# A change to a kernel

A Trainium2 kernel in raw Bass. Each change is traced through the code before it is run; then its result is given, and at the end why.

## The inputs

The reference program's inputs, by name, type and shape:

~~~text
x: float32 [8, 256, 128]
ctx_1024: float32 [8, 512, 128]
g_xattn: float32 [1]
g_ffn: float32 [1]
L0_xattn_ln_gamma: float32 [128]
L0_xattn_ln_beta: float32 [128]
L0_xattn_w_q: float32 [128, 1024]
L0_xattn_w_kv: float32 [128, 2048]
L0_xattn_w_out: float32 [1024, 128]
L0_xattn_b_out: float32 [128]
L0_xattn_gate: float32 [1]
L0_ffn_gate_w: float32 [128, 8]
L0_ffn_w1: float32 [8, 128, 512]
L0_ffn_w2: float32 [8, 512, 128]
~~~

## The kernel

This version passes the check below. Parts that the changes do not touch are left out, as marked.

~~~python
from contextlib import ExitStack
import concourse.bass as bass
from concourse import mybir
F32 = mybir.dt.float32
F32R = mybir.dt.float32r
F16 = mybir.dt.float16
BF16 = mybir.dt.bfloat16
U32 = mybir.dt.uint32
ALU = mybir.AluOpType
ACT = mybir.ActivationFunctionType
AX = mybir.AxisListType
P = 128
def gated_block(nc, x, ctx_1024, g_xattn, g_ffn, ln_gamma, ln_beta, w_q, w_kv, w_out, b_out, gate,
                gate_w, w1, w2, out):
    B, SQ, D = x.shape
    SK = ctx_1024.shape[1]
    INNER = w_q.shape[1]
    DH = 64
    H = INNER // DH
    PAIRS = H // 2
    QT = SQ // P
    KT = SK // P
    TT = B * QT
    E, _, F = w1.shape
    FT = F // P
    CAP = 160
    SLOTS = E * CAP
    ST_TILES = SLOTS // P
    SCALE = float(DH) ** -0.5
    EPS = 1e-5
    KQ = SK + SQ
    BQ, BK, AK, AQ = 0, SQ, KQ, KQ + SK
    STW = 2 * KQ
    H_QLO, H_KHI, H_QHI, H_KLO, H_QHI2 = 0, SQ, SQ + SK, 2 * SQ + SK, 2 * KQ
    HLW = 2 * KQ + SQ
    LIFT = 0.875
    BUFS = 4
    DROPPED = 4096.0
    xe_dram = nc.dram_tensor("expert_rows_in", (SLOTS, D), F32).ap()
    ye_dram = nc.dram_tensor("expert_rows_out", (SLOTS, D), F32).ap()
    with ExitStack() as ctx:
        def sb(name, shape, dt):
            return ctx.enter_context(nc.sbuf_tensor(name, shape, dt))
        def pb(name, shape, dt=F32):
            return ctx.enter_context(nc.psum_tensor(name, shape, dt))
        def sem(name):
            return ctx.enter_context(nc.semaphore(name))
# ... lines 48 to 54 left out
        w_lo = sb("w_lo", [P, 3 * INNER], F32R)
        wo = sb("wo", [P, PAIRS, D], F32)
        bo = sb("bo", [1, D], F32)
        ones1 = sb("ones1", [1, P], F32)
        X1 = sb("X1", [P, TT, D], F32)
        ctx_raw = sb("ctx_raw", [P, KT, D], F32)
        cT_hi = sb("cT_hi", [P, SK], F32R)
        cT_lo = sb("cT_lo", [P, SK], F32R)
        HL = sb("HL", [P, 2, HLW], F32R)
        ST = sb("ST", [P, BUFS, 2, STW], F32R)
        VH = sb("VH", [P, KT, H, DH + 2], F16)
        VL = sb("VL", [P, KT, H, DH], F16)
        P32 = sb("P32", [P, 2, KT * SQ], F32)
        PARTS = sb("PARTS", [P, 2, 2, 2, KT * SQ], F16)
        PHI, PLO = PARTS[:, 0], PARTS[:, 1]
        parts32 = PARTS[:].rearrange("p a b h n -> p (a b h n)").bitcast(F32)
        wraw = parts32[:, 0:3 * INNER]
        MX = sb("MX", [P, 2, 2, QT], F32)
        MROW = sb("MROW", [2, 2, 2, SQ], F32R)
        rden = sb("rden", [P, 2, 2 * QT], F32)
        O = sb("O", [P, QT, INNER], F32)
        OT = sb("OT", [P, QT * PAIRS, P], F32)
# ... lines 77 to 98 left out
        with ExitStack() as early:
            xT_hi = early.enter_context(nc.sbuf_tensor("xT_hi", [P, TT * P], F32R))
            xT_lo = early.enter_context(nc.sbuf_tensor("xT_lo", [P, TT * P], F32R))
# ... lines 102 to 159 left out
        v_hi_done = sem("v_hi_done")
        v_lo_done = sem("v_lo_done")
        pv_done = sem("pv_done")
        rden_done = sem("rden_done")
        norm_done = sem("norm_done")
        ot_psum = sem("ot_psum")
        ot_done = sem("ot_done")
        proj_psum = sem("proj_psum")
# ... lines 168 to 192 left out
        gathered = sem("gathered")
        final_done = sem("final_done")
        out_done = sem("out_done")
        x_t = x.rearrange("b (t p) d -> p (b t) d", p=P)
        out_t = out.rearrange("b (t p) d -> p (b t) d", p=P)
        ctx_t = ctx_1024.rearrange("b (t p) d -> b p t d", p=P)
        def slots(b):
            for hp in range(PAIRS):
                yield b * PAIRS + hp, hp
        def is_last(b):
            return isinstance(b, int) and b == B - 1
        def is_first(b):
            return isinstance(b, int) and b == 0
        def each_batch(eng, body):
            body(0)
            with eng.Fori(1, B - 1) as b:
                body(b)
            body(B - 1)
        def stack_value(b, hp):
            return b * (64 * PAIRS // BUFS) + 64 * (hp // BUFS + 1)
        def mrow_value(b, hp):
            return b * (32 * PAIRS // 2) + 32 * (hp // 2 + 1)
        def next_pair(b, hp, k):
            return (b, hp + k) if hp + k < PAIRS else (b + 1, hp + k - PAIRS)
        block = ctx.enter_context(nc.Block())
        @block.sync
        def _(sp):
            sp.dma_start(X1[:], x_t).then_inc(x_in, 16)
            sp.dma_start(ctx_raw[:], ctx_t[0]).then_inc(ctx_in, 16)
            sp.dma_start(wraw[:, 0:INNER], w_q).then_inc(w_in, 16)
            sp.dma_start(wraw[:, INNER:3 * INNER], w_kv).then_inc(w_in, 16)
            sp.dma_start(gamma[:], ln_gamma.rearrange("(p o) -> p o", o=1)).then_inc(small_in, 16)
# ... lines 225 to 227 left out
            sp.dma_start(bo[:], b_out.rearrange("(o n) -> o n", o=1)).then_inc(wo_in, 16)
            sp.dma_start(wo[:], w_out.rearrange("(c p) n -> p c n", p=P)).then_inc(wo_in, 16)
            sp.dma_start(gw[:], gate_w).then_inc(exp_w_in, 16)
            sp.dma_start(w1s[:], w1.rearrange("e d f -> d e f")).then_inc(exp_w_in, 16)
            sp.wait_ge(zeros_done, 1)
            sp.dma_start(xe_dram.rearrange("(p t) d -> p (t d)", p=P), zeros[:, 0:SLOTS]).then_inc(zeros_out, 16)
            def stacks(b, hp):
                j = b * PAIRS + hp
                buf, par = hp % BUFS, hp % 2
                sp.wait_ge(kq_lo_done, 2 * j + 2)
                sp.wait_ge(kq_hi_done, 2 * j + 2)
                if not (is_first(b) and hp < BUFS):
                    sp.wait_ge(score_psum, 4 * j - 4 * (BUFS - 1))
                for h in range(2):
                    parts = HL[64 * h:64 * h + 64, par, :].bitcast(F32)
                    both = bass.AP(parts.tensor, parts.offset, [parts.ap[0], [SQ, 2], [1, KQ]])
                    sp.dma_start(ST[0:64, buf, h, :].bitcast(F32).rearrange("p (g n) -> p g n", g=2), both)\
                      .then_inc(stack_in[buf], 16)
                    sp.dma_start(ST[64:128, buf, h, AK:STW].bitcast(F32), parts[:, H_KLO:H_KLO + KQ])\
                      .then_inc(stack_in[buf], 16)
            def max_rows(b, hp):
                j = b * PAIRS + hp
                buf, par = hp % BUFS, hp % 2
                sp.wait_ge(mrow_lo_done, j + 1)
                for r in range(2):
                    dst = ST[64 + r:65 + r, buf, :, BQ:BK]
                    sp.dma_start(dst.bitcast(F32), MROW[:, par, r, :].bitcast(F32)).then_inc(mrow_in[par], 16)
            sp.wait_ge(stack_consts, 4)
            stacks(0, 0)
            stacks(0, 1)
            max_rows(0, 0)
            def batch(b):
                for j, hp in slots(b):
                    if hp == 0 and not is_last(b):
                        sp.wait_ge(ctxt_psum, b + 1)
                        sp.dma_start(ctx_raw[:], ctx_t[b + 1]).then_inc(ctx_in, 16)
                    if not (is_last(b) and hp + 2 >= PAIRS):
                        stacks(*next_pair(b, hp, 2))
                    if not (is_last(b) and hp + 1 >= PAIRS):
                        max_rows(*next_pair(b, hp, 1))
            each_batch(sp, batch)
            sp.wait_ge(kq_psum, B * PAIRS)
            sp.dma_start(w2s[:], w2.rearrange("e (c p) d -> p e c d", p=P)).then_inc(w2_in, 16)
            sp.wait_ge(scattered, 16 * TT)
            sp.dma_start(xe, xe_dram.rearrange("(t p) d -> p t d", p=P)).then_inc(xe_in, 16)
            sp.wait_ge(yrow_done, 3)
            sp.dma_start(ye_dram.rearrange("(t p) d -> p t d", p=P), yrows).then_inc(ye_out, 16)
            sp.wait_ge(final_done, TT)
            sp.dma_start(out_t, X1[:]).then_inc(out_done, 16)
            sp.wait_ge(out_done, 16)
        @block.gpsimd
        def _(pool):
# ... lines 280 to 295 left out
            def batch(b):
                for j, hp in slots(b):
                    for h in range(2):
                        par = hp % 2
                        pool.wait_ge(exp_done, 4 * j + 2 * h + 2)
                        pool.wait_ge(phi0_done if h == 0 else phi1_done, j + 1)
                        if not (is_first(b) and hp < 2):
                            pool.wait_ge(pv_done, 2 * j - 4 + h + 1)
                        pool.tensor_tensor(PLO[:, par, h, :], P32[:, h, :], PHI[:, par, h, :],
                                           ALU.subtract).then_inc(plo_done, 1)
# ... lines 306 to 313 left out
            for t in range(TT):
                pool.indirect_dma_start(out=xe_dram, out_offset=bass.IndirectOffsetOnAxis(slot[:, t:t + 1], 0),
                                        in_=tok[:, t, :], in_offset=None, bounds_check=SLOTS - 1,
                                        oob_is_err=False).then_inc(scattered, 16)
            pool.wait_ge(ye_out, 16)
            pool.wait_ge(fetch_zero, 1)
            for t in range(TT):
                pool.indirect_dma_start(out=fetched[:, t, :], out_offset=None, in_=ye_dram,
                                        in_offset=bass.IndirectOffsetOnAxis(slot[:, t:t + 1], 0),
                                        bounds_check=SLOTS - 1, oob_is_err=False).then_inc(gathered, 16)
        @block.scalar
        def _(act):
# ... lines 326 to 340 left out
            def ctxt_hi(b):
                act.wait_ge(ctxt_psum, b + 1)
                act.activation(cT_hi[:], psX[:], ACT.Copy).then_inc(ctxt_hi_done, 1)
            def kq_hi(b, hp):
                j = b * PAIRS + hp
                act.wait_ge(kq_psum, j + 1)
                if not (is_first(b) and hp < 2):
                    pb_, php = (b, hp - 2) if hp >= 2 else (b - 1, hp - 2 + PAIRS)
                    act.wait_ge(stack_in[php % BUFS], stack_value(pb_, php))
                act.activation(HL[:, hp % 2, H_KHI:H_KHI + KQ], psKQ[:, 0:KQ], ACT.Copy).then_inc(kq_hi_done, 1)
                act.activation(HL[:, hp % 2, H_QHI2:H_QHI2 + SQ], psKQ[:, SK:KQ], ACT.Copy).then_inc(kq_hi_done, 1)
            def v_hi(b, half, kt):
                n = b * 2 * KT + half * KT + kt
                act.wait_ge(v_psum, n + 1)
                act.activation(VH[:, kt, 8 * half:8 * half + 8, 0:DH],
                               psX[:].rearrange("p (h d) -> p h d", d=DH), ACT.Copy).then_inc(v_hi_done, 1)
            def ot_copy(b, i):
                act.wait_ge(ot_psum, b * 4 + i + 1)
                if not (is_first(b)):
                    act.wait_ge(proj_psum, b)
                act.activation(OT[:, 4 * i:4 * i + 4, :], psX[:].rearrange("p (t c) -> p t c", c=P),
                               ACT.Copy).then_inc(ot_done, 1)
            def exps(j, c, first_pairs):
                h = c // 2
                act.wait_ge(score_psum, 4 * j + c + 1)
                if not (first_pairs):
                    act.wait_ge(plo_done, 2 * j - 2 + h + 1)
                act.activation(P32[:, h, 512 * (c % 2):512 * (c % 2) + 512], psS[c % 2][:], ACT.Exp,
                               scale=SCALE).then_inc(exp_done, 1)
            ctxt_hi(0)
            kq_hi(0, 0)
            kq_hi(0, 1)
            for kt in range(KT):
                v_hi(0, 0, kt)
            act.wait_ge(xt_lo_done, TT // 4)
            def batch(b):
                for j, hp in slots(b):
                    start = is_first(b) and hp == 0
                    exps(j, 0, start)
                    exps(j, 1, start)
                    exps(j, 2, start)
                    if not (is_last(b) and hp + 2 >= PAIRS):
                        kq_hi(*next_pair(b, hp, 2))
                    exps(j, 3, start)
                    act.wait_ge(exp_done, 4 * j + 4)
                    if not (is_first(b) and hp < 2):
                        act.wait_ge(pv_done, 2 * j - 2)
                    act.activation(PHI[:, hp % 2, 1, :], P32[:, 1, :], ACT.Copy).then_inc(phi1_done, 1)
                    if hp == 1 and not is_first(b):
                        for i in range(4):
                            ot_copy(b - 1, i)
                    if hp in (3, 4):
                        for kt in (2 * hp - 6, 2 * hp - 5):
                            v_hi(b, 1, kt)
                    if hp == 5 and not is_last(b):
                        ctxt_hi(b + 1)
                    if hp in (6, 7) and not is_last(b):
                        for kt in (2 * hp - 12, 2 * hp - 11):
                            v_hi(b + 1, 0, kt)
            each_batch(act, batch)
            for i in range(4):
                ot_copy(B - 1, i)
            for i in range(TT // 4):
                act.wait_ge(tokt_psum, i + 1)
                act.activation(tT[:, 512 * i:512 * i + 512], psS[i % 2][:], ACT.Copy).then_inc(tokt_done, 1)
            act.wait_ge(route, 2)
            act.activation(lexp[:], cand[:], ACT.Exp).then_inc(lexp_done, 1)
            for i in range(3):
# ... lines 409 to 419 left out
        def _(dve):
# ... lines 421 to 423 left out
            dve.memset(hot_padded[:, 0:TT, :], 0.0).then_inc(stack_consts, 1)
            def normalise(n, dst):
                for t in range(TT):
                    dve.bn_stats(stats[:, t, :], X1[:, t, :]).then_inc(stats_done, 1)
                for t in range(TT):
                    dve.wait_ge(stats_done, TT * n + t + 1)
                    dve.bn_aggr(mv[:, t, :], stats[:, t, :]).then_inc(mv_done, 1)
                dve.wait_ge(mv_done, TT * n + TT)
            dve.wait_ge(x_in, 16)
            normalise(0, None)
            dve.tensor_scalar(vv[:], mv[:, :, 1], 1.0 + EPS, EPS * EPS, ALU.mult, ALU.add).then_inc(vv_done, 1)
            dve.wait_ge(rstd_done, 1)
            for t in range(TT):
                dve.tensor_scalar(OT[:, t, :], X1[:, t, :], mv[:, t, 0:1], rstd[:, t:t + 1], ALU.subtract,
                                  ALU.mult).then_inc(xn_done, 1)
            for c in range(3):
# ... lines 440 to 449 left out
            def ctxt_lo(b):
                dve.wait_ge(ctxt_hi_done, b + 1)
                dve.tensor_tensor(cT_lo[:], psX[:], cT_hi[:].bitcast(F32), ALU.subtract).then_inc(ctxt_lo_done, 1)
            def kq_lo(b, hp):
                j = b * PAIRS + hp
                dve.wait_ge(kq_hi_done, 2 * j + 2)
                hl = HL[:, hp % 2, :]
                dve.tensor_tensor(hl[:, H_KLO:H_KLO + SK], psKQ[:, 0:SK],
                                  hl[:, H_KHI:H_KHI + SK].bitcast(F32), ALU.subtract).then_inc(kq_lo_done, 1)
                dve.tensor_tensor(hl[:, H_QLO:H_QLO + SQ], psKQ[:, SK:KQ],
                                  hl[:, H_QHI:H_QHI + SQ].bitcast(F32), ALU.subtract).then_inc(kq_lo_done, 1)
            def v_lo(b, half, kt):
                n = b * 2 * KT + half * KT + kt
                dve.wait_ge(v_hi_done, n + 1)
                dve.tensor_tensor(VL[:, kt, 8 * half:8 * half + 8, :], psX[:].rearrange("p (h d) -> p h d", d=DH),
                                  VH[:, kt, 8 * half:8 * half + 8, 0:DH], ALU.subtract).then_inc(v_lo_done, 1)
            def row_max(b, hp, h):
                j = b * PAIRS + hp
                dve.wait_ge(smax_psum, 2 * j + h + 1)
                if not (is_first(b) and hp < 2):
                    dve.wait_ge(mt_psum, j - 1)
                dve.tensor_reduce(MX[:, hp % 2, h, :], psM[:], AX.X, ALU.max).then_inc(max_done, 1)
            def max_row(b, hp):
                j = b * PAIRS + hp
                par = hp % 2
                dve.wait_ge(mt_psum, j + 1)
                if not (is_first(b) and hp < 2):
                    pb_, php = (b, hp - 2) if hp >= 2 else (b - 1, hp - 2 + PAIRS)
                    dve.wait_ge(mrow_in[par], mrow_value(pb_, php))
                dve.tensor_scalar(MROW[:, par, 0, :], psX[0:2, 0:SQ], -1.0, None, ALU.mult).then_inc(mrow_hi_done, 1)
                dve.wait_ge(mrow_hi_done, j + 1)
                dve.scalar_tensor_tensor(out=MROW[:, par, 1, :], in0=psX[0:2, 0:SQ], scalar=-1.0,
                                         in1=MROW[:, par, 0, :].bitcast(F32), op0=ALU.mult, op1=ALU.subtract)\
                   .then_inc(mrow_lo_done, 1)
            def normalise_heads(b, hp, start_of_all):
                j = b * PAIRS + hp
                sums = psO[:, 0:2 * QT * (DH + 1)].rearrange("p (g d) -> p g d", d=DH + 1)
                dve.wait_ge(pv_done, 2 * j + 2)
                dve.reciprocal(rden[:, hp % 2, :], sums[:, :, DH]).then_inc(rden_done, 1)
                dve.wait_ge(rden_done, j + 1)
                if hp == 0 and not start_of_all:
                    dve.wait_ge(ot_psum, b * 4)
                if start_of_all:
                    dve.wait_ge(zeros_out, 16)
                o = O[:, :, P * hp:P * hp + P].rearrange("p q (h d) -> p h q d", h=2)
                dve.tensor_tensor(o, sums[:, :, 0:DH].rearrange("p (h q) d -> p h q d", h=2),
                                  rden[:, hp % 2, :].rearrange("p (h q) -> p h q", h=2).unsqueeze(3)
                                  .to_broadcast([P, 2, QT, DH]), ALU.mult).then_inc(norm_done, 1)
            def add_attention(b):
                dve.wait_ge(proj_psum, b + 1)
                xs = X1[:, bass.ds(b * QT, QT), :]
                dve.scalar_tensor_tensor(out=xs, in0=psX[:, 0:QT * D].rearrange("p (q d) -> p q d", q=QT),
                                         scalar=gscale[:, 0:1], in1=xs, op0=ALU.mult, op1=ALU.add).then_inc(x1_done, 1)
            ctxt_lo(0)
            kq_lo(0, 0)
            kq_lo(0, 1)
            for kt in range(KT):
                v_lo(0, 0, kt)
            row_max(0, 0, 0)
            row_max(0, 0, 1)
            max_row(0, 0)
            dve.wait_ge(gscale_done, 1)
            def batch(b):
                for j, hp in slots(b):
                    more1 = not (is_last(b) and hp + 1 >= PAIRS)
                    if more1:
                        row_max(*next_pair(b, hp, 1), 0)
                        row_max(*next_pair(b, hp, 1), 1)
                    dve.wait_ge(exp_done, 4 * j + 2)
                    if not (is_first(b) and hp < 2):
                        dve.wait_ge(pv_done, 2 * j - 3)
                    dve.tensor_copy(PHI[:, hp % 2, 0, :], P32[:, 0, :]).then_inc(phi0_done, 1)
                    if not (is_last(b) and hp + 2 >= PAIRS):
                        kq_lo(*next_pair(b, hp, 2))
                    if more1:
                        max_row(*next_pair(b, hp, 1))
                    if not (is_first(b) and hp == 0):
                        pb_, php = (b, hp - 1) if hp >= 1 else (b - 1, PAIRS - 1)
                        normalise_heads(pb_, php, is_first(b) and hp == 1)
                    if hp == 2 and not is_first(b):
                        add_attention(b - 1)
                    if hp in (3, 4):
                        for kt in (2 * hp - 6, 2 * hp - 5):
                            v_lo(b, 1, kt)
                    if hp == 5 and not is_last(b):
                        ctxt_lo(b + 1)
                    if hp in (6, 7) and not is_last(b):
                        for kt in (2 * hp - 12, 2 * hp - 11):
                            v_lo(b + 1, 0, kt)
            each_batch(dve, batch)
            normalise_heads(B - 1, PAIRS - 1, False)
            add_attention(B - 1)
            dve.wait_ge(x1_done, B)
            normalise(1, None)
            dve.tensor_scalar(vv[:], mv[:, :, 1], EPS, None, ALU.add).then_inc(vv_done, 1)
            dve.wait_ge(rstd_done, 2)
            for t in range(TT):
                dve.tensor_scalar(tok[:, t, :], X1[:, t, :], mv[:, t, 0:1], rstd[:, t:t + 1], ALU.subtract,
                                  ALU.mult).then_inc(tok_done, 1)
            def wide(a):
                return a.unsqueeze(2).to_broadcast([P, TT, E])
            step = [0]
            def then(ins):
                step[0] += 1
                ins.then_inc(route, 1)
                dve.wait_ge(route, step[0])
# ... lines 556 to 566 left out
            then(dve.reciprocal(prob[:], lmax[:]))
            then(dve.tensor_scalar(prob[:], prob[:], tgates[:, 2:3], None, ALU.mult))
            dve.wait_ge(pos_psum, 1)
            then(dve.tensor_tensor(pose[:], psO[:, 0:TT * E].rearrange("p (t e) -> p t e", e=E), hot, ALU.mult))
# ... lines 571 to 588 left out
        def _(pe):
            def matmul3(dst, hi_l, lo_l, hi_r, lo_r):
                pe.matmul(dst, hi_l, hi_r, start=True, stop=False)
                pe.matmul(dst, hi_l, lo_r, start=False, stop=False)
                return pe.matmul(dst, lo_l, hi_r, start=False, stop=True)
            x_free = [None]
            def wait_x(free_when):
                if x_free[0]:
                    pe.wait_ge(*x_free[0])
                x_free[0] = free_when
            def ctx_transposes(b):
                pe.wait_ge(ctx_in, 16 * b + 16)
                wait_x((ctxt_lo_done, b + 1))
                for kt in range(KT):
                    last = pe.transpose(psX[:, P * kt:P * kt + P], ctx_raw[:, kt, :], ident[:])
                last.then_inc(ctxt_psum, 1)
            def kq_project(b, hp):
                j = b * PAIRS + hp
                if not (is_first(b) and hp == 0):
                    pe.wait_ge(kq_lo_done, 2 * j)
                if hp == 0:
                    pe.wait_ge(ctxt_lo_done, b + 1)
                k_cols = slice(INNER + P * hp, INNER + P * hp + P)
                q_cols = slice(P * hp, P * hp + P)
                xs = bass.ds(b * SQ, SQ)
                matmul3(psKQ[:, 0:SK], w_hi[:, k_cols], w_lo[:, k_cols], cT_hi[:], cT_lo[:])
                matmul3(psKQ[:, SK:KQ], w_hi[:, q_cols], w_lo[:, q_cols], xT_hi[:, xs], xT_lo[:, xs])\
                    .then_inc(kq_psum, 1)
            def v_project(b, half, kt):
                wait_x((v_lo_done, b * 2 * KT + half * KT + kt + 1))
                pe.wait_ge(ctxt_lo_done, b + 1)
                cs = slice(P * kt, P * kt + P)
                ws = slice(2 * INNER + 512 * half, 2 * INNER + 512 * half + 512)
                matmul3(psX[:], cT_hi[:, cs], cT_lo[:, cs], w_hi[:, ws], w_lo[:, ws]).then_inc(v_psum, 1)
            def max_scores(b, hp, h):
                j = b * PAIRS + hp
                buf = hp % BUFS
                if h == 0:
                    pe.wait_ge(stack_in[buf], stack_value(b, hp))
                if not (is_first(b) and hp == 0 and h == 0):
                    pe.wait_ge(max_done, 2 * j + h)
                for qt in range(QT):
                    last = pe.matmul(psM[:, qt, :], ST[:, buf, h, AQ + P * qt:AQ + P * qt + P],
                                     ST[:, buf, h, AK:AQ], start=True, stop=True)
                last.then_inc(smax_psum, 1)
            def max_transpose(b, hp):
                j = b * PAIRS + hp
                pe.wait_ge(max_done, 2 * j + 2)
                wait_x((mrow_lo_done, j + 1))
                for qt in range(QT):
                    last = pe.transpose(psX[0:2, P * qt:P * qt + P], MX[:, hp % 2, :, qt], ident[:])
                last.then_inc(mt_psum, 1)
            def scores(b, hp, c):
                j = b * PAIRS + hp
                buf, h = hp % BUFS, c // 2
                if c == 0:
                    pe.wait_ge(mrow_in[hp % 2], mrow_value(b, hp))
                if not (is_first(b) and hp == 0 and c < 2):
                    pe.wait_ge(exp_done, 4 * j + c - 1)
                for i in range(2):
                    kt = 2 * (c % 2) + i
                    dst = psS[c % 2][:, SQ * i:SQ * i + SQ]
                    pe.matmul(dst, ST[:, buf, h, AK + P * kt:AK + P * kt + P], ST[:, buf, h, AQ:STW], start=True, stop=False)
                    last = pe.matmul(dst, ST[:, buf, h, BK + P * kt:BK + P * kt + P], ST[:, buf, h, BQ:BK],
                                     start=False, stop=True)
                last.then_inc(score_psum, 1)
            def values(b, hp, h):
                j = b * PAIRS + hp
                par, head = hp % 2, 2 * hp + h
                pe.wait_ge(plo_done, 2 * j + h + 1)
                if h == 0:
                    if not (is_first(b) and hp == 0):
                        pe.wait_ge(norm_done, j)
                    if hp % 4 == 0:
                        pe.wait_ge(v_lo_done, b * 2 * KT + KT * (hp // 4 + 1))
                for qt in range(QT):
                    g = (h * QT + qt) * (DH + 1)
                    for kt in range(KT):
                        cs = slice(SQ * kt + P * qt, SQ * kt + P * qt + P)
                        phi, plo = PHI[:, par, h, cs], PLO[:, par, h, cs]
                        first_, last_ = kt == 0, kt == KT - 1
                        pe.matmul(psO[:, g:g + DH + 1], phi, VH[:, kt, head, 0:DH + 1], start=first_, stop=False)
                        pe.matmul(psO[:, g:g + DH], phi, VL[:, kt, head, :], start=False, stop=False)
                        last = pe.matmul(psO[:, g:g + DH + 1], plo, VH[:, kt, head, 0:DH + 1], start=False,
                                         stop=last_)
                last.then_inc(pv_done, 1)
            def o_transposes(b, i):
                wait_x((ot_done, b * 4 + i + 1))
                if i == 0:
                    pe.wait_ge(norm_done, b * PAIRS + PAIRS)
                for n in range(4):
                    qt, pair = divmod(4 * i + n, PAIRS)
                    last = pe.transpose(psX[:, P * n:P * n + P], O[:, qt, P * pair:P * pair + P], ident[:])
                last.then_inc(ot_psum, 1)
            def project(b):
                wait_x((x1_done, b + 1))
                pe.wait_ge(ot_done, b * 4 + 4)
                for qt in range(QT):
                    dst = psX[:, D * qt:D * qt + D]
                    pe.matmul(dst, ones1[:], bo[:], start=True, stop=False)
                    for pair in range(PAIRS):
                        last = pe.matmul(dst, OT[:, qt * PAIRS + pair, :], wo[:, pair, :], start=False,
                                         stop=(pair == PAIRS - 1))
                last.then_inc(proj_psum, 1)
            pe.wait_ge(ident_ready, 1)
            for i in range(TT // 4):
                wait_x((xt_f32, i + 1))
                for n in range(4):
                    pe.wait_ge(xn_done, 4 * i + n + 1)
                    last = pe.transpose(psX[:, P * n:P * n + P], OT[:, 4 * i + n, :], ident[:])
                last.then_inc(xt_psum, 1)
            ctx_transposes(0)
            pe.wait_ge(w_lo_done, 3)
            pe.wait_ge(xt_lo_done, TT // 4)
            kq_project(0, 0)
            kq_project(0, 1)
            pe.wait_ge(stack_consts, 4)
            for kt in range(KT):
                v_project(0, 0, kt)
            max_scores(0, 0, 0)
            max_scores(0, 0, 1)
            max_transpose(0, 0)
            pe.wait_ge(wo_in, 32)
            def batch(b):
                if not is_first(b):
                    x_free[0] = (v_lo_done, b * 2 * KT + KT)
                for j, hp in slots(b):
                    more1 = not (is_last(b) and hp + 1 >= PAIRS)
                    more2 = not (is_last(b) and hp + 2 >= PAIRS)
                    older = not (is_first(b) and hp == 0)
                    prev = (b, hp - 1) if hp >= 1 else (b - 1, PAIRS - 1)
                    if more1:
                        max_scores(*next_pair(b, hp, 1), 0)
                    scores(b, hp, 0)
                    scores(b, hp, 1)
                    if older:
                        values(*prev, 0)
                    if more1:
                        max_scores(*next_pair(b, hp, 1), 1)
                    scores(b, hp, 2)
                    if more2:
                        kq_project(*next_pair(b, hp, 2))
                    if more1:
                        max_transpose(*next_pair(b, hp, 1))
                    scores(b, hp, 3)
                    if older:
                        values(*prev, 1)
                    if hp == 1 and not is_first(b):
                        for i in range(4):
                            o_transposes(b - 1, i)
                    if hp == 2 and not is_first(b):
                        project(b - 1)
                    if hp in (3, 4):
                        for kt in (2 * hp - 6, 2 * hp - 5):
                            v_project(b, 1, kt)
                    if hp == 5 and not is_last(b):
                        ctx_transposes(b + 1)
                    if hp in (6, 7) and not is_last(b):
                        for kt in (2 * hp - 12, 2 * hp - 11):
                            v_project(b + 1, 0, kt)
                if is_last(b):
                    values(b, PAIRS - 1, 0)
                    values(b, PAIRS - 1, 1)
                    for i in range(4):
                        o_transposes(b, i)
                    project(b)
            each_batch(pe, batch)
            for i in range(TT // 4):
                if i >= 2:
                    pe.wait_ge(tokt_done, i - 1)
                for n in range(4):
                    pe.wait_ge(tok_done, 4 * i + n + 1)
                    last = pe.transpose(psS[i % 2][:, P * n:P * n + P], tok[:, 4 * i + n, :], ident[:])
                last.then_inc(tokt_psum, 1)
            pe.wait_ge(tokt_done, TT // 4)
            pe.wait_ge(exp_w_in, 32)
            for t in range(TT):
                last = pe.matmul(psX[:, E * t:E * t + E], tT[:, P * t:P * t + P], gw[:], start=True, stop=True)
            last.then_inc(logit_psum, 1)
            pe.wait_ge(route, 5)
            pe.wait_ge(pool_consts, 3)
            hots = hot_padded[:].rearrange("p t e -> p (t e)")
            pe.matmul(psO[:, 0:TT * E], tri[:], hots[:, TT * E:2 * TT * E], start=True, stop=False)
            for s in range(1, TT):
                last = pe.matmul(psO[:, 0:TT * E], ones_bf[:], hots[:, (TT - s) * E:(2 * TT - s) * E],
                                 start=False, stop=(s == TT - 1))
            last.then_inc(pos_psum, 1)
            pe.wait_ge(xe_in, 16)
            for i in range(3):
                if i == 2:
                    pe.wait_ge(xet_done, 1)
                for n in range(min(4, ST_TILES - 4 * i)):
                    last = pe.transpose(psS[i % 2][:, P * n:P * n + P], xe[:, 4 * i + n, :], ident[:])
                last.then_inc(xet_psum, 1)
            pe.wait_ge(xet_done, 3)
            pe.wait_ge(w2_in, 16)
            def up(e):
                for i in range(2):
                    if e:
                        pe.wait_ge(h_done, 2 * e - 1 + i)
                    for f in (2 * i, 2 * i + 1):
                        last = pe.matmul(psM[:, i, (f % 2) * CAP:(f % 2) * CAP + CAP], w1s[:, e, P * f:P * f + P],
                                         xeT[:, e * CAP:(e + 1) * CAP], start=True, stop=True)
                    last.then_inc(h_psum, 1)
            def down(e):
                pe.wait_ge(h_done, 2 * e + 2)
                if e >= 2:
                    pe.wait_ge(y_done, e - 1)
                for f in range(FT):
                    last = pe.matmul([psO, psX][e % 2][:, 0:CAP], w2s[:, e, f, :], hT[:, e % 2, f, :],
                                     start=(f == 0), stop=(f == FT - 1))
                last.then_inc(y_psum, 1)
            for e in range(E):
                up(e)
# ... lines 803 to 806 left out
            for i in range(3):
                if i == 2:
                    pe.wait_ge(yrow_done, 1)
                for n in range(min(4, ST_TILES - 4 * i)):
                    s = 4 * i + n
                    last = pe.transpose(psS[i % 2][:, P * n:P * n + P], yT[:, P * s:P * s + P], ident[:])
                last.then_inc(yrow_psum, 1)
_INS = ['x', 'ctx_1024', 'g_xattn', 'g_ffn', 'L0_xattn_ln_gamma', 'L0_xattn_ln_beta', 'L0_xattn_w_q',
        'L0_xattn_w_kv', 'L0_xattn_w_out', 'L0_xattn_b_out', 'L0_xattn_gate', 'L0_ffn_gate_w',
        'L0_ffn_w1', 'L0_ffn_w2']
_OUTS = [((8, 256, 128), 'float32')]
def kernel(**inputs):
# ... lines 819 to 824 left out
    for name in _INS:
        a = _np.ascontiguousarray(inputs[name])
        arrays[f"in_{name}_dram"] = a
        args[name] = nc.dram_tensor(f"in_{name}_dram", a.shape, _mybir.dt.from_np(a.dtype), kind="ExternalInput").ap()
    for i, (shape, dtype) in enumerate(_OUTS):
        dt = _mybir.dt.from_np(_np.dtype(dtype))
        out = nc.dram_tensor(f"out_{i}_dram", shape, dt, kind="ExternalOutput").ap()
# ... lines 832 to 838 left out
~~~

## The check

Each version is built for the chip and then run in the instruction-level simulator with its race detector on. The run must end, and the outputs must be finite and agree with the reference within bounds. A version can fail by a data race, a semaphore race, a deadlock, NaN or inf, wrong values, a read of memory that it has not written, or a refusal by the build. The simulator fills memory that was never written with NaN and refuses most reads of bytes that still belong to an earlier tile. The race detector takes semaphore waits and drains, with what follows from them, as order. Queue order serves between TensorE's matmuls and transposes, except in the row-tile case below; on another engine it does not order a compute instruction's write after an earlier compute instruction's read, whatever the distance. It also counts as data races, when nothing orders them, two engines on one PSUM bank and 32-partition quadrant, reads included; two matmuls from different row tiles of one tiling mode into one bank and quadrant; and two Pool instructions in which different Q7 cores both read or both write the same 16 partitions, the cores being counted from each operand's start partition. A wait on an engine's compute instruction covers its earlier compute instructions. Most reads of SBUF or PSUM bytes last written under another tensor's name are refused, padding included.

## Change 1, to the kernel above

~~~diff
--- before.py
+++ after.py
@@ -34,7 +34,8 @@
     H_QLO, H_KHI, H_QHI, H_KLO, H_QHI2 = 0, SQ, SQ + SK, 2 * SQ + SK, 2 * KQ
     HLW = 2 * KQ + SQ
     LIFT = 0.875
-    BUFS = 4
+    AHEAD = 3
+    BUFS = AHEAD + 1
     DROPPED = 4096.0
     xe_dram = nc.dram_tensor("expert_rows_in", (SLOTS, D), F32).ap()
     ye_dram = nc.dram_tensor("expert_rows_out", (SLOTS, D), F32).ap()
@@ -199,6 +200,8 @@
         def slots(b):
             for hp in range(PAIRS):
                 yield b * PAIRS + hp, hp
+        def back(b, hp, k):
+            return (b, hp - k) if hp >= k else (b - 1, hp - k + PAIRS)
         def is_last(b):
             return isinstance(b, int) and b == B - 1
         def is_first(b):
@@ -212,6 +215,15 @@
             return b * (64 * PAIRS // BUFS) + 64 * (hp // BUFS + 1)
         def mrow_value(b, hp):
             return b * (32 * PAIRS // 2) + 32 * (hp // 2 + 1)
+        V_PRE = [(0, kt) for kt in range(KT - 1)]
+        V_GROUPS = {0: (0, 0, KT - 1), 5: (1, 0, 0), 6: (1, 0, 1), 7: (1, 0, 2)}
+        V_GROUPS.update({1 + kt: (0, 1, kt) for kt in range(KT)})
+        OT_STEPS = {1: (0, 1), 2: (2, 3)}
+        PROJECT_STEP = 3
+        CTX_STEP = 4
+        def v_group(b, hp):
+            later, half, kt = V_GROUPS[hp]
+            return None if later and is_last(b) else (b + later, half, kt)
         def next_pair(b, hp, k):
             return (b, hp + k) if hp + k < PAIRS else (b + 1, hp + k - PAIRS)
         block = ctx.enter_context(nc.Block())
@@ -253,18 +265,18 @@
                     dst = ST[64 + r:65 + r, buf, :, BQ:BK]
                     sp.dma_start(dst.bitcast(F32), MROW[:, par, r, :].bitcast(F32)).then_inc(mrow_in[par], 16)
             sp.wait_ge(stack_consts, 4)
-            stacks(0, 0)
-            stacks(0, 1)
+            for hp in range(AHEAD):
+                stacks(0, hp)
             max_rows(0, 0)
             def batch(b):
                 for j, hp in slots(b):
                     if hp == 0 and not is_last(b):
                         sp.wait_ge(ctxt_psum, b + 1)
                         sp.dma_start(ctx_raw[:], ctx_t[b + 1]).then_inc(ctx_in, 16)
-                    if not (is_last(b) and hp + 2 >= PAIRS):
-                        stacks(*next_pair(b, hp, 2))
                     if not (is_last(b) and hp + 1 >= PAIRS):
                         max_rows(*next_pair(b, hp, 1))
+                    if not (is_last(b) and hp + AHEAD >= PAIRS):
+                        stacks(*next_pair(b, hp, AHEAD))
             each_batch(sp, batch)
             sp.wait_ge(kq_psum, B * PAIRS)
             sp.dma_start(w2s[:], w2.rearrange("e (c p) d -> p e c d", p=P)).then_inc(w2_in, 16)
@@ -368,10 +380,10 @@
                 act.activation(P32[:, h, 512 * (c % 2):512 * (c % 2) + 512], psS[c % 2][:], ACT.Exp,
                                scale=SCALE).then_inc(exp_done, 1)
             ctxt_hi(0)
-            kq_hi(0, 0)
-            kq_hi(0, 1)
-            for kt in range(KT):
-                v_hi(0, 0, kt)
+            for hp in range(AHEAD):
+                kq_hi(0, hp)
+            for half, kt in V_PRE:
+                v_hi(0, half, kt)
             act.wait_ge(xt_lo_done, TT // 4)
             def batch(b):
                 for j, hp in slots(b):
@@ -379,24 +391,20 @@
                     exps(j, 0, start)
                     exps(j, 1, start)
                     exps(j, 2, start)
-                    if not (is_last(b) and hp + 2 >= PAIRS):
-                        kq_hi(*next_pair(b, hp, 2))
+                    if not (is_last(b) and hp + AHEAD >= PAIRS):
+                        kq_hi(*next_pair(b, hp, AHEAD))
                     exps(j, 3, start)
                     act.wait_ge(exp_done, 4 * j + 4)
                     if not (is_first(b) and hp < 2):
                         act.wait_ge(pv_done, 2 * j - 2)
                     act.activation(PHI[:, hp % 2, 1, :], P32[:, 1, :], ACT.Copy).then_inc(phi1_done, 1)
-                    if hp == 1 and not is_first(b):
-                        for i in range(4):
+                    if v_group(b, hp):
+                        v_hi(*v_group(b, hp))
+                    if hp in OT_STEPS and not is_first(b):
+                        for i in OT_STEPS[hp]:
                             ot_copy(b - 1, i)
-                    if hp in (3, 4):
-                        for kt in (2 * hp - 6, 2 * hp - 5):
-                            v_hi(b, 1, kt)
-                    if hp == 5 and not is_last(b):
+                    if hp == CTX_STEP and not is_last(b):
                         ctxt_hi(b + 1)
-                    if hp in (6, 7) and not is_last(b):
-                        for kt in (2 * hp - 12, 2 * hp - 11):
-                            v_hi(b + 1, 0, kt)
             each_batch(act, batch)
             for i in range(4):
                 ot_copy(B - 1, i)
@@ -501,10 +509,10 @@
                 dve.scalar_tensor_tensor(out=xs, in0=psX[:, 0:QT * D].rearrange("p (q d) -> p q d", q=QT),
                                          scalar=gscale[:, 0:1], in1=xs, op0=ALU.mult, op1=ALU.add).then_inc(x1_done, 1)
             ctxt_lo(0)
-            kq_lo(0, 0)
-            kq_lo(0, 1)
-            for kt in range(KT):
-                v_lo(0, 0, kt)
+            for hp in range(AHEAD):
+                kq_lo(0, hp)
+            for half, kt in V_PRE:
+                v_lo(0, half, kt)
             row_max(0, 0, 0)
             row_max(0, 0, 1)
             max_row(0, 0)
@@ -512,31 +520,27 @@
             def batch(b):
                 for j, hp in slots(b):
                     more1 = not (is_last(b) and hp + 1 >= PAIRS)
+                    if not (is_first(b) and hp < 2):
+                        normalise_heads(*back(b, hp, 2), is_first(b) and hp == 2)
                     if more1:
                         row_max(*next_pair(b, hp, 1), 0)
-                        row_max(*next_pair(b, hp, 1), 1)
                     dve.wait_ge(exp_done, 4 * j + 2)
                     if not (is_first(b) and hp < 2):
                         dve.wait_ge(pv_done, 2 * j - 3)
                     dve.tensor_copy(PHI[:, hp % 2, 0, :], P32[:, 0, :]).then_inc(phi0_done, 1)
-                    if not (is_last(b) and hp + 2 >= PAIRS):
-                        kq_lo(*next_pair(b, hp, 2))
                     if more1:
+                        row_max(*next_pair(b, hp, 1), 1)
                         max_row(*next_pair(b, hp, 1))
-                    if not (is_first(b) and hp == 0):
-                        pb_, php = (b, hp - 1) if hp >= 1 else (b - 1, PAIRS - 1)
-                        normalise_heads(pb_, php, is_first(b) and hp == 1)
-                    if hp == 2 and not is_first(b):
+                    if not (is_last(b) and hp + AHEAD >= PAIRS):
+                        kq_lo(*next_pair(b, hp, AHEAD))
+                    if v_group(b, hp):
+                        v_lo(*v_group(b, hp))
+                    if hp == PROJECT_STEP and not is_first(b):
                         add_attention(b - 1)
-                    if hp in (3, 4):
-                        for kt in (2 * hp - 6, 2 * hp - 5):
-                            v_lo(b, 1, kt)
-                    if hp == 5 and not is_last(b):
+                    if hp == CTX_STEP and not is_last(b):
                         ctxt_lo(b + 1)
-                    if hp in (6, 7) and not is_last(b):
-                        for kt in (2 * hp - 12, 2 * hp - 11):
-                            v_lo(b + 1, 0, kt)
             each_batch(dve, batch)
+            normalise_heads(B - 1, PAIRS - 2, False)
             normalise_heads(B - 1, PAIRS - 1, False)
             add_attention(B - 1)
             dve.wait_ge(x1_done, B)
@@ -700,52 +704,47 @@
             ctx_transposes(0)
             pe.wait_ge(w_lo_done, 3)
             pe.wait_ge(xt_lo_done, TT // 4)
-            kq_project(0, 0)
-            kq_project(0, 1)
+            for hp in range(AHEAD):
+                kq_project(0, hp)
             pe.wait_ge(stack_consts, 4)
-            for kt in range(KT):
-                v_project(0, 0, kt)
+            for half, kt in V_PRE:
+                v_project(0, half, kt)
             max_scores(0, 0, 0)
             max_scores(0, 0, 1)
             max_transpose(0, 0)
             pe.wait_ge(wo_in, 32)
             def batch(b):
                 if not is_first(b):
-                    x_free[0] = (v_lo_done, b * 2 * KT + KT)
+                    x_free[0] = (v_lo_done, b * 2 * KT + KT - 1)
                 for j, hp in slots(b):
                     more1 = not (is_last(b) and hp + 1 >= PAIRS)
-                    more2 = not (is_last(b) and hp + 2 >= PAIRS)
+                    ahead = not (is_last(b) and hp + AHEAD >= PAIRS)
                     older = not (is_first(b) and hp == 0)
-                    prev = (b, hp - 1) if hp >= 1 else (b - 1, PAIRS - 1)
                     if more1:
                         max_scores(*next_pair(b, hp, 1), 0)
                     scores(b, hp, 0)
                     scores(b, hp, 1)
                     if older:
-                        values(*prev, 0)
+                        values(*back(b, hp, 1), 0)
                     if more1:
                         max_scores(*next_pair(b, hp, 1), 1)
+                    if v_group(b, hp):
+                        v_project(*v_group(b, hp))
                     scores(b, hp, 2)
-                    if more2:
-                        kq_project(*next_pair(b, hp, 2))
+                    if ahead:
+                        kq_project(*next_pair(b, hp, AHEAD))
                     if more1:
                         max_transpose(*next_pair(b, hp, 1))
                     scores(b, hp, 3)
                     if older:
-                        values(*prev, 1)
-                    if hp == 1 and not is_first(b):
-                        for i in range(4):
+                        values(*back(b, hp, 1), 1)
+                    if hp in OT_STEPS and not is_first(b):
+                        for i in OT_STEPS[hp]:
                             o_transposes(b - 1, i)
-                    if hp == 2 and not is_first(b):
+                    if hp == PROJECT_STEP and not is_first(b):
                         project(b - 1)
-                    if hp in (3, 4):
-                        for kt in (2 * hp - 6, 2 * hp - 5):
-                            v_project(b, 1, kt)
-                    if hp == 5 and not is_last(b):
+                    if hp == CTX_STEP and not is_last(b):
                         ctx_transposes(b + 1)
-                    if hp in (6, 7) and not is_last(b):
-                        for kt in (2 * hp - 12, 2 * hp - 11):
-                            v_project(b + 1, 0, kt)
                 if is_last(b):
                     values(b, PAIRS - 1, 0)
                     values(b, PAIRS - 1, 1)
~~~

### Trace

1. The diff, hunk by hunk.
 - Constants: `AHEAD = 3`, `BUFS = AHEAD + 1`, still 4.
 - Helpers: `back`, `V_PRE`, `V_GROUPS`, `OT_STEPS`, `PROJECT_STEP`, `CTX_STEP`, `v_group`.
 - SP: three `stacks` in the prelude; in a step `max_rows(+1)` now precedes `stacks(+3)`. Touches HL, ST, MROW, `stack_in`, `mrow_in`.
 - Act: three `kq_hi` and three `v_hi` first; in a step `kq_hi(+3)`, one `v_hi` after the PHI copy, `ot_copy` in two halves, `ctxt_hi` at step 4.
 - DVE prelude: three `kq_lo`, three `v_lo`.
 - DVE step: `normalise_heads` of the pair two back comes first, `row_max(...,1)` follows the PHI copy, then `max_row`, `kq_lo(+3)`, one `v_lo`. The tail normalises two pairs.
 - PE: three `kq_project`, three `v_project`; in a step one `v_project` sits before `scores(b, hp, 2)`; transposes of O at steps 1 and 2, projection at 3, context at 4. Touches psX, psKQ, psO.

2. Sizes. `out` is (8, 256, 128), so B=8, SQ=256, QT=2, TT=16. `psS` copies of 512 columns into P32's KT*SQ give KT=4, SK=512. Two halves of 512 give INNER=1024, PAIRS=8. No buffer grows, since BUFS remains 4.

3. Do the names build? `v_group(0, 0)` reads `V_GROUPS[0] = (0, 0, 3)` and returns (0, 0, 3), a non-empty tuple and so true. Keys are 0, 1 to 4 from the comprehension, and 5, 6, 7, so every step has an entry. Under `Fori`, `b + later` and `b - 1` are the kind of expression that the printed code already forms. No operand shape changes. Nothing here is refused.

4. Can HL, with two parities, take three pairs ahead? `kq_hi(0, 2)` writes HL[:, 0] after `act.wait_ge(stack_in[0], stack_value(0, 0))` = 64. `stacks(0, 0)` issues four DMAs of 16, which is 64, and needs only `kq_lo_done` 2 and `kq_hi_done` 2, both from pair 0. The full count means that the data has landed. `kq_lo(0, 2)` follows through `kq_hi_done` 6. Closed in the prelude; for pair 3 the wait is `stack_in[1] >= 64`, closed alike.

5. Can ST's four buffers take it? `stacks` for pair 4 (buffer 0) waits `score_psum >= 4*4 - 12 = 4`, all four chunks of pair 0. For pair 11 the wait is 32, the end of pair 7. `max_rows` for pair 4 comes on SP after `stacks` for pair 4, so its write to rows 64 and 65 is behind the same wait. Its columns 0:256 are disjoint from 768:1536 of the lower stack DMA. Closed.

6. psKQ: `kq_project(0, 2)` waits `kq_lo_done >= 4`, which covers both subtractions of pair 1. They follow Act's copies through `kq_hi_done`. Closed.

7. psX in the prelude on PE: ctx transposes, then `v_project` for kt 0, 1, 2, each setting `x_free` to `(v_lo_done, n+1)`. Act and DVE do three `v_hi`/`v_lo` matching V_PRE, so `v_lo_done` reaches 3. `max_transpose(0, 0)` calls `wait_x`, which waits `v_lo_done >= 3`, and sets `x_free = (mrow_lo_done, 1)`. DVE runs its three `v_lo` before `max_row(0, 0)`. The prelude runs through on the printed waits.

8. Batch 0, step 0 on PE. `max_scores(0, 1, 0)` waits `stack_in[1] >= 64` and `max_done >= 2`; met. `scores(0,0,0)` waits `mrow_in[0] >= 32`; met by the prelude's `max_rows(0, 0)`. `scores(0,0,1)` has no exp wait. `max_scores(0, 1, 1)` waits `max_done >= 3`, from DVE's `row_max(0, 1, 0)`; met. Then `v_project(0, 0, 3)` waits `mrow_lo_done >= 1`, met, and leaves `x_free = (v_lo_done, 4)`. `scores(0,0,2)` waits `exp_done >= 1`; met. `kq_project(0, 3)` waits `kq_lo_done >= 6`; met. `max_transpose(0, 1)` waits `max_done >= 4`, then its `wait_x` makes PE wait for `v_lo_done >= 4`.

9. Who gives the fourth `v_lo_done`? Only `v_lo(0, 0, 3)`, in DVE's step 0. DVE's order there is `row_max(0,1,0)`, the PHI copy behind `exp_done >= 2`, `row_max(0,1,1)`, `max_row(0, 1)`, `kq_lo(0, 3)`, `v_lo(0, 0, 3)`. `max_row(0, 1)` begins with `dve.wait_ge(mt_psum, 2)`. The second `mt_psum` increment is on the last transpose of PE's `max_transpose(0, 1)`, which stands behind `v_lo_done >= 4`. PE waits for DVE and DVE for PE, in one unbroken circle. Could another instruction increment either semaphore? Every printed `v_lo_done` increment is in `v_lo`, every `mt_psum` increment in `max_transpose`.

10. Act closes a second circle at the same spot. `v_lo(0,0,3)` needs `v_hi_done >= 4`, from `v_hi(0, 0, 3)`, which Act issues after `exps(0, 3)`. That waits `score_psum >= 4`, the increment of `scores(0, 0, 3)`, which PE issues after `max_transpose(0, 1)`. So even with DVE's order aside, PE cannot pass.

11. Did the earlier code have this? There `v_project` stood after `max_transpose` and `scores(.., 3)` in a step, and `v_hi`, `v_lo` stood after the matching work, so psX passed in one order on all three queues. The new PE position alone is moved ahead of its consumers' order.

12. Other places. `normalise_heads` first for pair 0 is called at step 2 with `start_of_all` true, so the `zeros_out` wait survives. `values(j-1, 0)` waits `norm_done >= j-1`, given by DVE at the start of step j. In batch 1, DVE's step 2 starts with `normalise_heads(1, 0)`, which waits `ot_psum >= 4`, but PE issues `o_transposes(0, 2)` and `(0, 3)` only at the end of its step 2, after `max_scores(1, 3, 1)`, which needs `row_max(1, 3, 0)` from behind that DVE wait. That is a later circle of the same kind.

13. Is anything met before step 0's circle? The prelude accesses of steps 4 to 7 are ordered by full DMA counts and engine semaphores, and the left-out lines are untouched. The circle depends on no timing: it holds in the first trip on every schedule. The forecast is that the run stops in batch 0, step 0, with PE on `v_lo_done` 4, DVE on `mt_psum` 2 and Act on `score_psum` 4; the batch 1 circle ranks behind it.

Verdict before the run: it deadlocks (chance of passing: 2 in 100).

### Result

The version deadlocked.

~~~text
DeadlockException: Deadlock detected!
simulate(): machine quiescent with 25 timeline(s) still parked — deadlock:
  core 0 I-1807: parked on SemWait { wait: SyncWait { sync_type: semaphore, id: 134, ant_name: Some("mt_psum"), wait_mode: sem_ge_imm, wait_value: Some(2), wait_reg: None }, receive_overhead_ns: 7 }
  core 0 I-2812: parked on SemWait { wait: SyncWait { sync_type: semaphore, id: 146, ant_name: Some("v_lo_done"), wait_mode: sem_ge_imm, wait_value: Some(4), wait_reg: None }, receive_overhead_ns: 29 }
[cut]
~~~

## Trying a fix

Step 9 found this: I-1807 is DVE's `max_row(0, 1)` on `mt_psum` 2, I-2812 PE's `max_transpose(0, 1)` on `v_lo_done` 4; the rest is cut. `v_project` must follow `max_transpose`, as both consumers and the `x_free` reset expect. Step 12's circle needs all `o_transposes` in step 1.

~~~diff
--- before.py
+++ after.py
@@ -219,5 +219,5 @@
         V_GROUPS = {0: (0, 0, KT - 1), 5: (1, 0, 0), 6: (1, 0, 1), 7: (1, 0, 2)}
         V_GROUPS.update({1 + kt: (0, 1, kt) for kt in range(KT)})
-        OT_STEPS = {1: (0, 1), 2: (2, 3)}
+        OT_STEPS = {1: (0, 1, 2, 3)}
         PROJECT_STEP = 3
         CTX_STEP = 4
@@ -729,6 +729,4 @@
                     if more1:
                         max_scores(*next_pair(b, hp, 1), 1)
-                    if v_group(b, hp):
-                        v_project(*v_group(b, hp))
                     scores(b, hp, 2)
                     if ahead:
@@ -739,4 +737,6 @@
                     if older:
                         values(*back(b, hp, 1), 1)
+                    if v_group(b, hp):
+                        v_project(*v_group(b, hp))
                     if hp in OT_STEPS and not is_first(b):
                         for i in OT_STEPS[hp]:
~~~

psX now passes in one order: row maxima, values, O transposes, projection, context. The fourth `ot_psum` of a batch comes in step 1, before DVE's wait in step 2. `v_lo_done` still ends each batch at 8b + 11, as the reset wants. The new risk is that the last `v_project` follows the last `kq_psum`, which frees `w2s` to load; its 16 KiB likely reuse only `xT_hi` and `xT_lo`. No buffer grows, so a pass is likely. Chance of passing: 86 in 100.

The patched version passed the check.

The pass confirms the three hunks together, though not on a chip; none was tested alone. The patch cures both circles and gives up the early `v_project` and the split of the O transposes. "needs all" is too strong: pair 0 is read only by groups 0 and 2, though the unchanged wait counts four. "`v_lo_done` still ends each batch at 8b + 11" fails for the last, which ends at 64. The `w2s` placement guesses at left-out lines.

## Why change 1 failed

The rule comes from the code: psX is handed on through `wait_x`, so every queue must serve its users in the order in which PE issues them. Before the change all three queues did.

A chip would hang too, since the circle lies in the semaphore waits at any timing; the Trainium skill's page on debugging hangs lists an unsatisfiable set of semaphore waits among the usual causes. This was not run on a chip.

The trace in hindsight. Steps 8 to 10 decided it and hold. Act's wait in step 10 is not in the printed part of the message. Step 13's remark on left-out lines carries no weight in the circle.

Step 12's second circle is real in the code of the failing version, but no run showed it: `max_scores(1, 3, 1)` needs `max_done` 23, which stands behind DVE's wait for the transposes. The patched version lacks it, since all four groups are issued in PE's step 1, before anything that needs DVE's step 2.

To carry over. When one engine's use of a shared buffer, which each user gets only after the one before has finished with it, is moved in a software-pipelined step, list the buffer's users in that engine's order and check that every consuming queue serves them in the same order, with no consumer placed behind a wait that a later user must satisfy.
